# A change to a kernel

A Trainium2 kernel in raw Bass. Each change is traced through the code before it is run; then its result is given, and at the end why.

## The inputs

From the reference program:

~~~python
kernel_name = 'mk_seq_preln_d1_jaxref_r8_5503c7'
~~~

The reference program's inputs, by name, type and shape:

~~~text
L0_attn_x: float32 [8, 512, 256]
L0_attn_Wq: float32 [256, 256]
L0_attn_Wk: float32 [256, 256]
L0_attn_Wv: float32 [256, 256]
L0_attn_Wo: float32 [256, 256]
L0_attn_lambda_q1: float32 [8]
L0_attn_lambda_k1: float32 [8]
L0_attn_lambda_q2: float32 [8]
L0_attn_lambda_k2: float32 [8]
L0_attn_gamma: float32 [16]
L0_ffn_w1: float32 [682, 256]
L0_ffn_w3: float32 [682, 256]
L0_ffn_w2: float32 [256, 682]
~~~

## The kernel

This version passes the check below. Parts that the changes do not touch are left out, as marked.

~~~python
from contextlib import ExitStack
import numpy as np
import concourse.bass as bass
from concourse import mybir
F32, BF16, F16 = mybir.dt.float32, mybir.dt.bfloat16, mybir.dt.float16
ALU = mybir.AluOpType
ACT = mybir.ActivationFunctionType
AX = mybir.AxisListType
B, T, E = 8, 512, 256
H, HD = 16, 8
VD = 2 * HD
P = 128
NT = T // P
EC = E // P
HIDDEN = int(2 * E * 4 / 3)
HB = 114
NB = -(-HIDDEN // HB)
HPAD = HB * NB
QUADS = 2 * H // 4
SLOTS = 8
ROWS = 32
BLOCK = ROWS // (HD // 2)
SHIFT_ROW = 6
LAMBDA_INIT = 0.8 - 0.6 * float(np.exp(-0.3 * 12))
EPS = 1e-5
ROOT_VD = float(VD) ** 0.5
SQUARE_MAX = 2.0 ** 62 * (1 - 2.0 ** -20)
MEAN_MAX = 2.0 ** 124 * (1 - 2.0 ** -18)
SCALE = HD ** -0.5
HALF_SUM = 2.0 ** 15
ROW_SUM = 2.0 ** 9
SHIFT_UNIT = 2.0 ** 14
FLOOR = 1e-30
PASSES = ((0, 0), (0, 1), (1, 0))
Q_BLOCKS = ((0, 1, 2), (2, 1, 1))
K_BLOCKS = ((0, 2, 2), (1, 1, 1))
PV_SLOTS = (0, 2, 4, 6)
TILES = 16 * QUADS
S_BANKS = [n % 3 for n in range(TILES - 1)] + [1]
JOBS = {}
def _place(t, *job):
    JOBS.setdefault(t, []).append(job)
X1T_LAG = 1
AT_LAG = 2
X1T_AT = (7, 8)
QK_AT = (9, 11, 13, 15)
AT_AT = (18, 19)
OP_AT = (21, 23)
X2T_AT = (31, 33)
A_AT = (35, 39, 43, 47, 53, 59)
B_AT = (37, 41, 45, 51, 55, 61)
DN_AT = (3, 4, 5, 6)
V_AT = (29, 62)
LN1_AT = (1, 3, 4)
LN2_AT = (23, 27, 28)
ROPE_AT = {13: (0, 6), 18: (6, 11), 20: (11, 14), 24: (14, 16)}
CAST_AT = {18: (0, 1), 24: (2, 3)}
for _c in range(EC):
    _place(X1T_AT[_c], "pre", "X1T", _c)
for _j, _t in enumerate(QK_AT):
    _place(_t, "pre", "QK", _j)
for _h in range(2):
    _place(V_AT[_h], "pre", "V", _h)
for _k in range(QUADS):
    _place(8 * _k + 1, "att", "OT", _k)
    _place(8 * _k + 2, "att", "MT", _k)
for _n in range(2):
    _place(AT_AT[_n], "post", "AT", _n)
    _place(OP_AT[_n], "post", "OP", _n)
    _place(X2T_AT[_n], "post", "X2T", _n)
for _m in range(NB):
    _place(A_AT[_m], "post", "A", _m)
    _place(B_AT[_m], "post", "B", _m)
for _n in range(NT):
    _place(DN_AT[_n], "down", "DN", _n)
LAST_JOBS = {}
for _t, _jobs in JOBS.items():
    for _cat, _name, _n in _jobs:
        _t2 = {"A": 35 + 2 * _n, "B": 37 + 2 * _n, "DN": 14 + _n}.get(_name, _t)
        LAST_JOBS.setdefault(_t2, []).append((_cat, _name, _n))
def jobs_at(t, i):
    return (LAST_JOBS if i == B else JOBS).get(t, ())
ORDER = [job for t in sorted(JOBS) for job in JOBS[t]]
BANK = {job[1:]: n % 2 for n, job in enumerate(ORDER)}
PRE_USED = {("X1T", c): c for c in range(EC)} | {("QK", j): 2 + j for j in range(4)} | {("V", h): 6 + h for h in range(2)}
POST_USED = ({("AT", n): n for n in range(2)} | {("OP", n): 2 + n for n in range(2)} | {("X2T", n): 4 + n for n in range(2)}
             | {("A", m): 6 + 2 * m for m in range(NB)} | {("B", m): 7 + 2 * m for m in range(NB)})
NPRE, NPOST = len(PRE_USED), len(POST_USED)
def job_batch(cat, name, k, i):
    if cat == "pre":
        return i + 1, k
    if cat == "post":
        return i - 1, k
    if cat == "down":
        return i - 2, k
    if name == "OT":
        return (i, k - 2) if k >= 2 else (i - 1, k + 6)
    return (i, k + 1) if k < 7 else (i + 1, 0)
def wait(eng, sem, value):
    if value > 0:
        eng.wait_ge(sem, value)
def build(nc, x, wqk, wv, wo, w1, w3, w2, rope, ident_in, pads, lam_in, gamma_in, out):
    with ExitStack() as ctx:
        def sb(name, shape, dt):
            return ctx.enter_context(nc.sbuf_tensor(name, shape, dt))
        def pb(name, shape, dt):
            return ctx.enter_context(nc.psum_tensor(name, shape, dt))
        def sem(name):
            return ctx.enter_context(nc.semaphore(name))
        scratch = [nc.dram_tensor(f"stack_{s}", [2 * H, ROWS, T], F16).ap() for s in "qk"]
        ident = sb("ident", [P, P], F32)
        identh = sb("identh", [P, P], F16)
        ones = sb("ones", [P, P], F32)
        minus_half = sb("minus_half", [P, 8], F32)
        eps = sb("eps", [P, 8], F32)
        wqk_parts = sb("wqk_parts", [P, 2, EC, 4, P], F16)
        wv_parts = sb("wv_parts", [P, 2, EC, E], F16)
        wo_parts = sb("wo_parts", [P, 2, EC, E], F16)
        unscale = sb("unscale", [P, 4], F32)
        upscale = sb("upscale", [P, 4], F32)
        qk_l1 = sb("qk_l1", [P, 2], F32)
        exp_scale = sb("exp_scale", [P, 1], F32)
        t13 = sb("t13", [P, 2, EC, HPAD], F16)
        t2 = sb("t2", [HB, NB, E], F16)
        cos_sin = sb("cos_sin", [P, 2, T], F32)
        gcol = sb("gcol", [P, 1], F32)
        lam_v = sb("lam_v", [P, 4, HD], F32)
        lam_p = sb("lam_p", [P, 2, HD], F32)
        lam_s = sb("lam_s", [P, 2], F32)
        lam_e = sb("lam_e", [P, 2], F32)
        neg_lam = sb("neg_lam", [P, 1], F32)
        abs_sums = sb("abs_sums", [P, 5], F32)
        scales = sb("scales", [P, 3], F32)
        half = sb("half", [P, 3], F32)
        neg_half = sb("neg_half", [P, 3], F32)
        s13 = sb("s13", [P, 1], F32)
        out_scale = sb("out_scale", [P, 1], F32)
        q_stack = sb("q_stack", [P, QUADS, T], F16)
        k_stack = sb("k_stack", [P, QUADS, T], F16)
        probs = sb("probs", [P, 2, NT, 4, T], F32)
        v_sb = sb("v_sb", [P, 2, NT, H, VD + 1], F32)
        x_pre = sb("x_pre", [P, NT, E], F32)
        x_res = sb("x_res", [P, NT, E], F32)
        x1n = sb("x1n", [P, NT, E], F32)
        g = x1n[0:HB].rearrange("p (a n) e -> p a (n e)", a=2)
        xhT = sb("xhT", [P, 2, EC, T], F16)
        raw = sb("raw", [P, 4, T], F32)
        roped_even = sb("roped_even", [P, 2, T], F32)
        rope_tmp = sb("rope_tmp", [P, T], F32)
        parts = sb("parts", [P, 2, 2, 2, T], F16)
        row_max = sb("row_max", [P, 2, NT, 4], F32)
        max_parts = sb("max_parts", [P, NT, 4, 2], F16)
        max_rows = sb("max_rows", [8, 2, T], F16)
        o_sb = sb("o_sb", [P, T], F32)
        o_recip = sb("o_recip", [P, NT, 4], F32)
        o_scaled = sb("o_scaled", [P, 2, NT, 4, VD], F32)
        o_mul = sb("o_mul", [P, NT, 2, VD], F32)
        o_diff = sb("o_diff", [P, NT, 2, VD], F32)
        o_sq = sb("o_sq", [P, NT, 2, VD], F32)
        o_sum = sb("o_sum", [P, 8, VD // 2], F32)
        o_ms = sb("o_ms", [P, 8], F32)
        o_in = sb("o_in", [P, 8], F32)
        o_rms = sb("o_rms", [P, 8], F32)
        o_rms_in = sb("o_rms_in", [P, 8], F32)
        attn = sb("attn", [P, NT, E], F32)
        attnT = sb("attnT", [P, EC, T], F32)
        attn_parts = attnT[:, :, :].rearrange("p c t -> p (c t)").bitcast(F16).rearrange("p (a c t) -> p a c t", a=2, c=EC)
        x2 = sb("x2", [P, NT, E], F32)
        x2n = attnT[:, :, :].rearrange("p c (n e) -> p (c n) e", e=E)
        stats = [sb(f"stats{n}", [P, NT, 6], F32) for n in (1, 2)]
        mean_var = [sb(f"mean_var{n}", [P, NT, 2], F32) for n in (1, 2)]
        var_eps = [sb(f"var_eps{n}", [P, NT], F32) for n in (1, 2)]
        neg_mean = [sb(f"neg_mean{n}", [P, NT], F32) for n in (1, 2)]
        rstd = [sb(f"rstd{n}", [P, NT], F32) for n in (1, 2)]
        x2T = sb("x2T", [P, 2, EC, T], F16)
        th = x_res[0:HB].rearrange("p (a n) e -> p a (n e)", a=2)
        gate = sb("gate", [HB, T], F32)
        gT = sb("gT", [HB, 2, NB, T], F16)
        late = probs[:, 1].rearrange("p c s t -> p (c s t)")
        w13_raw = late[:, 0:2 * EC * HPAD].rearrange("p (w c h) -> p w c h", w=2, c=EC)
        w2_raw = late[0:HB, 2 * EC * HPAD:2 * EC * HPAD + NB * E].rearrange("p (m e) -> p m e", m=NB)
        below = late[:, 2 * EC * HPAD + NB * E:2 * EC * HPAD + NB * E + NB * E]
        raw_at = 2 * EC * HPAD + 2 * NB * E
        wqk_raw = late[:, raw_at:raw_at + EC * 4 * P].rearrange("p (c j m) -> p c j m", c=EC, j=4)
        wv_raw = late[:, raw_at + EC * 4 * P:raw_at + EC * 4 * P + EC * E].rearrange("p (c e) -> p c e", c=EC)
        wo_raw = late[:, raw_at + EC * 4 * P + EC * E:raw_at + EC * 4 * P + 2 * EC * E].rearrange("p (c e) -> p c e", c=EC)
        st_bank = [pb(f"st{n}", [P, T], F32) for n in range(2)]
        s_bank = [pb(f"s{n}", [P, T], F32) for n in range(3)]
        o_bank = pb("o_bank", [P, T], F32)
# ... lines 190 to 220 left out
        pre_used, mt_used, ot_used, post_used, down_used = (
            sem(n) for n in ("pre_used", "mt_used", "ot_used", "post_used", "down_used"))
        exp_done = sem("exp_done")
        o_copied = sem("o_copied")
        cast_done = sem("cast_done")
        x2h_done = sem("x2h_done")
        tanh_done = sem("tanh_done")
        ghi_done = sem("ghi_done")
        s_used = sem("s_used")
        max_hi = sem("max_hi")
        max_split = sem("max_split")
        seen = sem("seen")
        o_recip_done = sem("o_recip_done")
        o_step = sem("o_step")
        o_rms_done = sem("o_rms_done")
        o_masked = sem("o_masked")
        o_norm = sem("o_norm")
        ln_step = [sem(f"ln_step{n}") for n in (1, 2)]
        ln_center = [sem(f"ln_center{n}") for n in (1, 2)]
        ln_rstd = [sem(f"ln_rstd{n}") for n in (1, 2)]
        ln_out = [sem(f"ln_out{n}") for n in (1, 2)]
        rope_step = sem("rope_step")
        first_rope = sem("first_rope")
        glo_done = sem("glo_done")
        QK_READY = 2
        OUT_STEPS = 10
        CASTS, ROPE = 4, 16
        def rope_count(b, n):
            return ROPE * (b - 1) + 2 + n
        def job_used(name, n, b):
            if name == "OT":
                return ot_used, 8 * b + n + 1
            if name == "MT":
                return mt_used, 8 * b + n + 1
            if name == "DN":
                return down_used, NT * b + n + 1
            if (name, n) in PRE_USED:
                return pre_used, NPRE * b + PRE_USED[name, n] + 1
            return post_used, NPOST * b + POST_USED[name, n] + 1
        def max_slot(m, j):
            return 2 * (1 - m % 2) + j
        def runs(cat, name, k, att, pre, post, down):
            if cat == "pre":
                return pre
            if cat == "post":
                return post
            if cat == "down":
                return down
            if name == "OT":
                return att if k >= 2 else post
            return att if k < 7 else pre
        def job_bank(name, m, b):
            if b == B - 1:
                if name == "X2T":
                    return s_bank[1 + m]
                return (st_bank + s_bank)[(2 * m + "AB".index(name)) % 5]
            return d_bank[BANK[name, m]]
        x_v = x.rearrange("b (n p) e -> b p n e", p=P)
        out_v = out.rearrange("b (n p) e -> b p n e", p=P)
        block = ctx.enter_context(nc.Block())
        @block.sync
        def _(sp):
            def load_x(b, dst, done):
                sp.dma_start(dst[:, :, :], x_v[b]).then_inc(done, 16)
            def write_part(side, part):
                rows = scratch[side].rearrange("h (f c a) t -> (h f) c (a t)", c=BLOCK // 2, a=2)
                first, step, count = (Q_BLOCKS, K_BLOCKS)[side][part]
                src = parts[:, side, part].rearrange("p a t -> p (a t)")
                sp.dma_start(rows[:, first:first + step * (count - 1) + 1:step],
                             src.unsqueeze(1).to_broadcast([P, count, 2 * T])).then_inc(scr_written, 16)
            def write_parts(side, b):
                if side == 0:
                    for q in range(QUADS):
                        wait(sp, stack_loaded[q], 32 * b)
                sp.wait_ge(rope_step, rope_count(b, 8 if side == 0 else 16))
                for part in range(2):
                    write_part(side, part)
            def load_stack(b, q):
                if q == 0:
                    sp.wait_ge(scr_written, 64 * b + 64)
                if q == QUADS - 1:
                    wait(sp, st_ready, 128 * b)
                for side, dst in enumerate((q_stack, k_stack)):
                    src = scratch[side].rearrange("(g s) r t -> g (s r) t", s=4)
                    sp.dma_start(dst[:, q, :], src[q]).then_inc(stack_loaded[q], 16)
            def load_shift(b, q):
                sp.wait_ge(mt_used, 8 * b + q + 1)
                for slot in range(4):
                    row = ROWS * slot + SHIFT_ROW
                    sp.dma_start(q_stack[row:row + 2, q, :],
                                 max_rows[2 * slot:2 * slot + 2, q % 2, :]).then_inc(shift_loaded[q % 2], 16)
            def iteration(i, att, pre, post, down):
                if pre and not post:
                    sp.wait_ge(ln_out[0], 4)
                if pre:
                    load_x(i + 1, x_pre, ld_x)
                if att and post:
                    load_stack(i, 7)
                if post:
                    wait(sp, post_used, NPOST * (i - 1))
                    load_x(i - 1, x_res, ld_xres)
                for k in range(QUADS):
                    if down and k == 1:
                        sp.wait_ge(down_used, NT * (i - 1))
                        sp.dma_start(out_v[i - 2], x2[:, :, :]).then_inc(out_stored, 16)
                    if att and k < 7:
                        load_shift(i, k + 1)
                    if pre:
                        if k == 2:
                            write_parts(0, i + 1)
                        if k == 3:
                            write_parts(1, i + 1)
                        if k == 4:
                            for q in range(4):
                                load_stack(i + 1, q)
                        if k == 5:
                            load_stack(i + 1, 4)
                        if k == 6:
                            load_stack(i + 1, 5)
                        if k == 7:
                            load_shift(i + 1, 0)
                if pre:
                    load_stack(i + 1, 6)
            load_x(0, x_pre, ld_x)
            sp.dma_start(ident[:, :], ident_in).then_inc(ld_w["ident"], 16)
            sp.dma_start(wqk_raw, wqk.rearrange("(c p) j m -> p c j m", p=P)).then_inc(ld_w["qk"], 16)
            sp.dma_start(cos_sin[:, :, :], rope.rearrange("a p t -> p a t")).then_inc(ld_w["rope"], 16)
            sp.dma_start(lam_v[:, :, :], lam_in.partition_broadcast(P)).then_inc(ld_w["small"], 16)
            sp.dma_start(gcol[:, :], gamma_in).then_inc(ld_w["small"], 16)
            for w, src in enumerate((w1, w3)):
                sp.dma_start(w13_raw[:, w], src.rearrange("(c p) h -> p c h", p=P)).then_inc(ld_w["tern"], 16)
            sp.dma_start(w2_raw, w2.rearrange("(m p) e -> p m e", p=HB)).then_inc(ld_w["tern"], 16)
            sp.dma_start(wv_raw, wv.rearrange("(c p) e -> p c e", p=P)).then_inc(ld_w["vo"], 16)
            sp.dma_start(wo_raw, wo.rearrange("(c p) e -> p c e", p=P)).then_inc(ld_w["vo"], 16)
            for side in range(2):
                spare = scratch[side].rearrange("h (f r) t -> h f (r t)", r=BLOCK)[:, :, SHIFT_ROW * T:]
                sp.dma_start(spare, pads[side:side + 1].to_broadcast([2 * H, HD // 2, (BLOCK - SHIFT_ROW) * T])
                             ).then_inc(ld_w["pads"], 16)
            for done, value, side, part in ((cast_done, 2, 0, 0), (cast_done, 4, 1, 0), (rope_step, 2, 0, 1),
                                            (first_rope, 14, 1, 1)):
                sp.wait_ge(done, value)
                write_part(side, part)
            sp.wait_ge(ld_w["pads"], 32)
            for q in range(QUADS):
                load_stack(0, q)
            load_shift(0, 0)
            iteration(0, True, True, False, False)
            iteration(1, True, True, True, False)
            for i in range(2, B - 1):
                iteration(i, True, True, True, True)
            iteration(B - 1, True, False, True, True)
            iteration(B, False, False, True, True)
            iteration(B + 1, False, False, False, True)
            sp.wait_ge(out_stored, 16 * B)
        @block.tensor
        def _(pe):
            last_on_bank = {}
            def take_bank(name, n, b):
                if name in ("X2T", "A", "B") and b == B - 1:
                    if (name, n) == ("X2T", 0):
                        pe.wait_ge(exp_done, 128 * B)
                        pe.wait_ge(s_used, 128 * B)
                    job = 2 * n + "AB".index(name) if name in "AB" else 0
                    if job >= 5:
                        pe.wait_ge(post_used, NPOST * b + POST_USED["AB"[(job - 5) % 2], (job - 5) // 2] + 1)
                    return job_bank(name, n, b)
                bank = BANK[name, n if name not in ("OT", "MT") else job_slot[name, n]]
                if bank in last_on_bank:
                    s, v = job_used(*last_on_bank[bank])
                    wait(pe, s, v)
                last_on_bank[bank] = (name, n, b)
                return d_bank[bank]
            job_slot = {("OT", q): (q + 2) % 8 for q in range(8)} | {("MT", q): (q - 1) % 8 for q in range(8)}
            def transposed_scores(b, q, m):
                if m == 0:
                    sem_q = shift_loaded[q % 2]
                    pe.wait_ge(sem_q, 256 * b + 64 * (q // 2) + 64)
                chunk, pair = m // 2, m % 2
                for j in range(2):
                    wait(pe, exp_done, 128 * b + 16 * q + 2 * m + j - 1)
                    rows = slice(ROWS * (2 * pair + j), ROWS * (2 * pair + j) + ROWS)
                    pe.matmul(st_bank[j][:, :], k_stack[rows, q, chunk * P:chunk * P + P],
                              q_stack[rows, q, :], start=True, stop=True).then_inc(st_ready, 1)
            def scores(b, q, m):
                if m == 0:
                    pe.wait_ge(stack_loaded[q], 32 * b + 32)
                tile = m // 2
                for j in range(2):
                    n = 16 * q + 2 * m + j
                    back = next(d for d in range(1, 7) if S_BANKS[(n - d) % TILES] == S_BANKS[n])
                    wait(pe, s_used, 128 * b + n - back + 1)
                    rows = slice(ROWS * max_slot(m, j), ROWS * max_slot(m, j) + ROWS)
                    pe.matmul(s_bank[S_BANKS[n]][:, :], q_stack[rows, q, tile * P:tile * P + P],
                              k_stack[rows, q, :], start=True, stop=True).then_inc(s_ready, 1)
            def values(b, q, c):
                pe.wait_ge(exp_done, 128 * b + 16 * q + 4 * c + 4)
                if q == 0 and c == 0:
                    pe.wait_ge(pre_used, NPRE * b + NPRE)
                if c == 0:
                    wait(pe, o_copied, 8 * b + q)
                for slot in range(4):
                    head = 2 * q + slot // 2
                    mm = pe.matmul(o_bank[32 * slot:32 * slot + VD + 1, :], v_sb[:, b % 2, c, head, :],
                                   probs[:, q % 2, c, slot, :], start=(c == 0), stop=(c == NT - 1))
                mm.then_inc(pv_done, 1)
            def transpose_tiles(d, src, idn):
                for n in range(NT):
                    t = pe.transpose(d[:, n * P:n * P + P], src(n), idn)
                return t
            def dense(name, n, b):
                d = take_bank(name, n, b)
                if name == "X1T":
                    pe.wait_ge(ln_out[0], 4 * b + 4)
                    transpose_tiles(d, lambda t: x1n[:, t, n * P:n * P + P], ident[:, :]).then_inc(pre_ready, 1)
                elif name == "QK":
                    pe.wait_ge(pre_used, NPRE * b + QK_READY)
                    for c in range(EC):
                        for w, a in PASSES:
                            mm = pe.matmul(d[:, :], wqk_parts[:, w, c, n, :], xhT[:, a, c, :],
                                           start=(c == 0 and (w, a) == PASSES[0]), stop=(c == EC - 1 and (w, a) == PASSES[-1]))
                    mm.then_inc(pre_ready, 1)
                elif name == "V":
                    for t in range(2 * n, 2 * n + 2):
# ... lines 444 to 474 left out
                elif name in "AB":
# ... lines 476 to 481 left out
                    mm.then_inc(post_ready, 1)
                elif name == "DN":
                    for m in range(NB):
                        if n == 0:
# ... lines 486 to 489 left out
                    mm.then_inc(down_ready, 1)
            def iteration(i, att, pre, post, down):
                for t in range(8 * QUADS):
                    k, m = t // 8, t % 8
                    if att:
                        transposed_scores(i, k, m)
                    if k + 2 < QUADS and att:
                        scores(i, k + 2, m)
                    if k + 2 >= QUADS and pre:
                        scores(i + 1, k + 2 - QUADS, m)
                    if m in PV_SLOTS and (att if k else post):
                        values(*((i, k - 1) if k else (i - 1, QUADS - 1)), PV_SLOTS.index(m))
                    for cat, name, n in jobs_at(t, i):
                        if runs(cat, name, n, att, pre, post, down):
                            b, q = job_batch(cat, name, n, i)
                            dense(name, q, b)
# ... lines 506 to 513 left out
            for j in range(4):
                pe.wait_ge(qk_split, 2 if j < 2 else 4)
                dense("QK", j, 0)
            pe.wait_ge(abs_done, 6)
# ... lines 518 to 537 left out
        def _(act):
            def exps(b, q, m):
                chunk, pair = m // 2, m % 2
                for j in range(2):
                    n = 2 * m + j
                    act.wait_ge(st_ready, 128 * b + 16 * q + n + 1)
                    act.activation(probs[:, q % 2, chunk, 2 * pair + j, :], st_bank[j][:, :], ACT.Exp,
                                   scale=exp_unit).then_inc(exp_done, 1)
            def copy_x1T(b, c):
                act.wait_ge(pre_ready, NPRE * b + PRE_USED["X1T", c] + 1)
                act.copy(xhT[:, 0, c, :], d_bank[BANK["X1T", c]][:, :]).then_inc(xh_high, 1)
            def copy_raw(b, j):
                act.wait_ge(pre_ready, NPRE * b + PRE_USED["QK", j] + 1)
                if b > 0:
                    act.wait_ge(rope_step, rope_count(b, 0))
                act.copy(raw[:, j, :], d_bank[BANK["QK", j]][:, :]).then_inc(pre_used, 1)
            def copy_v(b, h):
                act.wait_ge(pre_ready, NPRE * b + PRE_USED["V", h] + 1)
                wait(act, pv_done, 32 * (b - 1))
                act.activation(v_sb[:, b % 2, 2 * h:2 * h + 2, :, 0:VD],
                               d_bank[BANK["V", h]][:, :].rearrange("p (n h e) -> p n h e", n=2, h=H), ACT.Copy,
                               scale=unscale[:, 0:1]).then_inc(pre_used, 1)
            def copy_o(b, q):
                act.wait_ge(pv_done, 32 * b + 4 * q + 4)
                wait(act, ot_ready, 8 * b + q)
                act.copy(o_sb[:, :], o_bank[:, :]).then_inc(o_copied, 1)
            def copy_max_rows(b, q):
                act.wait_ge(mt_ready, 8 * b + q + 1)
                if q >= 2:
                    act.wait_ge(shift_loaded[q % 2], 256 * b + 64 * (q // 2))
                else:
                    wait(act, shift_loaded[q % 2], 256 * b)
                d16 = d_bank[BANK["MT", (q - 1) % 8]][:, :].bitcast(F16)
                act.copy(max_rows[:, q % 2, :], d16[0:8, 0:T]).then_inc(mt_used, 1)
            def cast_part(b, n):
                side, a = n // 2, n % 2
                src = roped_even[:, side, :] if a == 0 else raw[:, 2 * side + 1, :]
                if n == 0:
                    wait(act, scr_written, 64 * b)
                if b == 0:
                    act.wait_ge(first_rope, 6 * side + 6)
                else:
                    act.wait_ge(rope_step, rope_count(b, 8 * side + 6))
                act.copy(parts[:, side, 0, a, :], src).then_inc(cast_done, 1)
            def copy_attnT(b, c):
                act.wait_ge(post_ready, NPOST * b + POST_USED["AT", c] + 1)
                act.copy(attn_parts[:, 0, c, :], d_bank[BANK["AT", c]][:, :]).then_inc(attn_high, 1)
            def x2_high(b, c):
                act.wait_ge(post_ready, NPOST * b + POST_USED["X2T", c] + 1)
                act.copy(x2T[:, 0, c, :], job_bank("X2T", c, b)[:, :]).then_inc(x2h_done, 1)
            def tanh(b, m):
                act.wait_ge(post_ready, NPOST * b + POST_USED["A", m] + 1)
                if m >= 2:
                    act.wait_ge(post_used, NPOST * b + POST_USED["A", m - 2] + 1)
                act.activation(th[:, m % 2, :], job_bank("A", m, b)[0:HB, :], ACT.Tanh,
                               scale=half[0:HB, 0:1]).then_inc(tanh_done, 1)
            def g_high(b, m):
                act.wait_ge(post_used, NPOST * b + POST_USED["B", m] + 1)
                act.copy(gT[:, 0, m, :], g[:, m % 2, :]).then_inc(ghi_done, 1)
            def iteration(i, att, pre, post, down):
                for t in range(8 * QUADS):
                    k, m = t // 8, t % 8
                    if m == 3 and (att if k < 7 else pre):
                        copy_max_rows(*job_batch("att", "MT", k, i))
                    if m == 7 and (att if k else post):
                        copy_o(*((i, k - 1) if k else (i - 1, QUADS - 1)))
                    for cat, name, n in jobs_at(t - 1, i):
                        if not runs(cat, name, n, att, pre, post, down):
                            continue
                        if name == "X1T":
                            copy_x1T(i + 1, n)
                        elif name == "QK":
                            copy_raw(i + 1, n)
                        elif name == "V":
                            copy_v(i + 1, n)
                        elif name == "AT":
                            copy_attnT(i - 1, n)
                        elif name == "X2T":
                            x2_high(i - 1, n)
                        elif name == "A":
                            tanh(i - 1, n)
                    if att:
                        if t == SLOTS and i == 0:
                            act.wait_ge(ternary, 3)
                            act.wait_ge(vo_split, 4)
                        exps(i, k, m)
                    if pre:
                        for n in CAST_AT.get(t, ()):
                            cast_part(i + 1, n)
                    for cat, name, n in jobs_at(t - 1, i):
                        if name == "B" and post:
                            g_high(i - 1, n)
            act.wait_ge(ld_w["qk"], 16)
# ... lines 631 to 654 left out
        def _(dve):
            def row_maxima(b, q, m):
                for j in range(2):
                    dve.wait_ge(s_ready, 128 * b + 16 * q + 2 * m + j + 1)
                    dve.tensor_reduce(row_max[:, q % 2, m // 2, max_slot(m, j):max_slot(m, j) + 1], s_bank[S_BANKS[16 * q + 2 * m + j]][:, :], AX.X,
                                      ALU.max).then_inc(s_used, 1)
            def split_max_high(b, q):
                dve.wait_ge(s_used, 128 * b + 16 * q + 16)
                wait(dve, mt_ready, 8 * b + q)
                dve.tensor_scalar(max_parts[:, :, :, 0], row_max[:, q % 2], -1.0 / SHIFT_UNIT, None,
                                  ALU.mult).then_inc(max_hi, 1)
            def split_max_low(b, q):
                dve.wait_ge(max_hi, 8 * b + q + 1)
                dve.scalar_tensor_tensor(out=max_parts[:, :, :, 1], in0=row_max[:, q % 2], scalar=-1.0 / SHIFT_UNIT,
                                         in1=max_parts[:, :, :, 0], op0=ALU.mult,
                                         op1=ALU.subtract).then_inc(max_split, 1)
            def o_view(q):
                return d_bank[BANK["OT", (q + 2) % 8]][:, :].rearrange("p (n s e) -> p n s e", n=NT, s=4)
            def out_recip(b, q):
                dve.wait_ge(ot_ready, 8 * b + q + 1)
                wait(dve, ot_used, 8 * b + q)
                dve.reciprocal(o_recip[:, :, :], o_view(q)[:, :, :, VD]).then_inc(o_recip_done, 1)
            def out_scale_heads(b, q):
                dve.wait_ge(o_recip_done, 8 * b + q + 1)
                wait(dve, o_step, OUT_STEPS * (8 * b + q - 2) + 2)
                dve.tensor_tensor(o_scaled[:, q % 2], o_view(q)[:, :, :, 0:VD],
                                  o_recip[:, :, :].unsqueeze(3).to_broadcast([P, NT, 4, VD]), ALU.mult).then_inc(ot_used, 1)
            def ln_stats(s, src, b, tiles=range(NT)):
                for n in tiles:
                    dve.bn_stats(stats[s][:, n, :], src[:, n, :]).then_inc(ln_step[s], 1)
            def ln_stats_written(s, b):
                wait(dve, ln_out[s], 4 * b)
                dve.wait_ge(ln_step[s], 8 * b + 4)
            def ln_aggregate(s, b):
                for n in range(NT):
                    dve.bn_aggr(mean_var[s][:, n, :], stats[s][:, n, :]).then_inc(ln_step[s], 1)
            def xh_low(b, c):
                dve.wait_ge(xh_high, 2 * b + c + 1)
                dve.tensor_tensor(xhT[:, 1, c, :], d_bank[BANK["X1T", c]][:, :], xhT[:, 0, c, :],
                                  ALU.subtract).then_inc(pre_used, 1)
            def attn_low(b, c):
                dve.wait_ge(attn_high, 2 * b + c + 1)
                dve.tensor_tensor(attn_parts[:, 1, c, :], d_bank[BANK["AT", c]][:, :], attn_parts[:, 0, c, :],
                                  ALU.subtract).then_inc(post_used, 1)
            def residual(b, h):
                dve.wait_ge(post_ready, NPOST * b + POST_USED["OP", h] + 1)
                if h == 0:
                    dve.wait_ge(ld_xres, 16 * b + 16)
                    wait(dve, out_stored, 16 * b)
                dve.scalar_tensor_tensor(out=x2[:, 2 * h:2 * h + 2, :],
                                         in0=d_bank[BANK["OP", h]][:, :].rearrange("p (n e) -> p n e", n=2),
                                         scalar=unscale[:, 1:2], in1=x_res[:, 2 * h:2 * h + 2, :], op0=ALU.mult,
                                         op1=ALU.add).then_inc(post_used, 1)
            def x2_low(b, c):
                dve.wait_ge(x2h_done, 2 * b + c + 1)
                dve.tensor_tensor(x2T[:, 1, c, :], job_bank("X2T", c, b)[:, :], x2T[:, 0, c, :],
                                  ALU.subtract).then_inc(post_used, 1)
            def gate_a(b, m):
                dve.wait_ge(post_used, NPOST * b + POST_USED["A", m])
                dve.wait_ge(tanh_done, NB * b + m + 1)
                dve.scalar_tensor_tensor(out=gate[:, :], in0=th[:, m % 2, :], scalar=1.0,
                                         in1=job_bank("A", m, b)[0:HB, :], op0=ALU.add,
                                         op1=ALU.mult).then_inc(post_used, 1)
            def gate_b(b, m):
                dve.wait_ge(post_used, NPOST * b + POST_USED["A", m] + 1)
                dve.wait_ge(post_ready, NPOST * b + POST_USED["B", m] + 1)
                wait(dve, glo_done, NB * b + max(m - 1, 0))
                dve.scalar_tensor_tensor(out=g[:, m % 2, :], in0=gate[:, :], scalar=0.125,
                                         in1=job_bank("B", m, b)[0:HB, :], op0=ALU.mult,
                                         op1=ALU.mult).then_inc(post_used, 1)
            def finish(b, n):
                dve.wait_ge(down_ready, NT * b + n + 1)
                dve.scalar_tensor_tensor(out=x2[:, n, :], in0=d_bank[BANK["DN", n]][:, 0:E], scalar=out_scale[:, 0:1],
                                         in1=x2[:, n, :], op0=ALU.mult, op1=ALU.add).then_inc(down_used, 1)
            def iteration(i, att, pre, post, down):
                for t in range(8 * QUADS):
                    k, m = t // 8, t % 8
                    if att if k < 7 else pre:
                        b, q = job_batch("att", "MT", k, i)
                        if m == 0:
                            split_max_high(b, q)
                        if m == 1:
                            split_max_low(b, q)
                    if m == 2 and (att if k >= 2 else post):
                        out_recip(*job_batch("att", "OT", k, i))
                        out_scale_heads(*job_batch("att", "OT", k, i))
                    if pre:
                        if t == LN1_AT[0]:
                            dve.wait_ge(ld_x, 16 * (i + 1) + 16)
                        if LN1_AT[0] <= t < LN1_AT[0] + 2:
                            ln_stats(0, x_pre, i + 1, [2 * (t - LN1_AT[0]), 2 * (t - LN1_AT[0]) + 1])
                        if t == LN1_AT[1]:
                            ln_aggregate(0, i + 1)
                        for cat, name, n in jobs_at(t - X1T_LAG, i):
                            if name == "X1T":
                                xh_low(i + 1, n)
                    if post:
                        for cat, name, n in jobs_at(t - AT_LAG, i):
                            if name == "AT":
                                attn_low(i - 1, n)
                        for h in range(2):
                            if t == OP_AT[h] + 1:
                                residual(i - 1, h)
                            if t == OP_AT[h] + 2:
                                dve.wait_ge(post_used, NPOST * (i - 1) + POST_USED["OP", h] + 1)
                                ln_stats(1, x2, i - 1, [2 * h, 2 * h + 1])
                        if t == LN2_AT[1]:
                            ln_aggregate(1, i - 1)
                        for cat, name, n in jobs_at(t - 2, i):
                            if name == "X2T":
                                x2_low(i - 1, n)
                            if name == "A":
                                gate_a(i - 1, n)
                        for cat, name, n in jobs_at(t - 1, i):
                            if name == "B":
                                gate_b(i - 1, n)
                    if down:
                        for cat, name, n in jobs_at(t - 1, i):
                            if name == "DN":
                                finish(i - 2, n)
                    if t == LN1_AT[1] - 1 and pre:
                        ln_stats_written(0, i + 1)
                    if t == LN2_AT[1] - 1 and post:
                        ln_stats_written(1, i - 1)
                    if k + 2 < QUADS and att:
                        row_maxima(i, k + 2, m)
                    if k + 2 >= QUADS and pre:
                        row_maxima(i + 1, k + 2 - QUADS, m)
# ... lines 783 to 799 left out
            def split_high(rawv, high, n, done):
                dve.tensor_scalar(high, rawv, upscale[:, n:n + 1], None, ALU.mult).then_inc(done, 1)
            def split_low(rawv, high, low, n, done):
                dve.scalar_tensor_tensor(out=low, in0=rawv, scalar=upscale[:, n:n + 1], in1=high, op0=ALU.mult,
                                         op1=ALU.subtract).then_inc(done, 1)
# ... lines 805 to 852 left out
            for a in range(2):
                v = roped_even[:, 1, :] if a == 0 else raw[:, 3, :]
                dve.wait_ge(cast_done, 2 + a + 1)
                dve.tensor_tensor(parts[:, 1, 1, a, :], v, parts[:, 1, 0, a, :], ALU.subtract).then_inc(first_rope, 1)
# ... lines 857 to 878 left out
                                             (w2_raw.rearrange("p m e -> p (m e)"), t2[:, :, :].rearrange("p m e -> p (m e)")))):
                rows, n = rawv.shape
                wait(dve, ternary, w)
                dve.tensor_scalar(below[0:rows, 0:n], rawv, neg_half[0:rows, w:w + 1], None, ALU.is_lt).then_inc(setup, 1)
                dve.wait_ge(setup, 6 + w)
                dve.scalar_tensor_tensor(out=dst, in0=rawv, scalar=half[0:rows, w:w + 1], in1=below[0:rows, 0:n],
                                         op0=ALU.is_gt, op1=ALU.subtract).then_inc(ternary, 1)
            split_high(wo_raw, wo_parts[:, 0], 1, vo_split)
            dve.wait_ge(vo_split, 3)
            split_low(wo_raw, wo_parts[:, 0], wo_parts[:, 1], 1, vo_split)
            for m in range(SLOTS):
                row_maxima(0, 0, m)
            split_max_high(0, 0)
            split_max_low(0, 0)
            for m in range(SLOTS):
                row_maxima(0, 1, m)
            iteration(0, True, True, False, False)
            iteration(1, True, True, True, False)
            for i in range(2, B - 1):
                iteration(i, True, True, True, True)
            iteration(B - 1, True, False, True, True)
            iteration(B, False, False, True, True)
            iteration(B + 1, False, False, False, True)
        @block.gpsimd
        def _(pool):
            def rope_ops(b, first, last):
                for n in range(first, last):
                    pool.wait_ge(rope_step, rope_count(b, n))
                    rotate_and_split(b, n)
            def rotate_and_split(b, n):
                cos, sin = cos_sin[:, 0, :], cos_sin[:, 1, :]
                for side, base in ((0, 0), (1, 8)):
                    even, odd, rot = raw[:, 2 * side, :], raw[:, 2 * side + 1, :], roped_even[:, side, :]
                    if n == base:
                        pool.wait_ge(pre_used, NPRE * b + PRE_USED["QK", 2 * side + 1] + 1)
                        return pool.tensor_tensor(rot, even, cos, ALU.mult).then_inc(rope_step, 1)
                    if n == base + 1:
                        return pool.tensor_tensor(rope_tmp[:, :], odd, sin, ALU.mult).then_inc(rope_step, 1)
                    if n == base + 2:
                        return pool.tensor_tensor(rot, rot, rope_tmp[:, :], ALU.subtract).then_inc(rope_step, 1)
                    if n == base + 3:
                        return pool.tensor_tensor(even, even, sin, ALU.mult).then_inc(rope_step, 1)
                    if n == base + 4:
                        return pool.tensor_tensor(odd, odd, cos, ALU.mult).then_inc(rope_step, 1)
                    if n == base + 5:
                        return pool.tensor_tensor(odd, even, odd, ALU.add).then_inc(rope_step, 1)
                side, a = n // 8, n % 2
                v = roped_even[:, side, :] if a == 0 else raw[:, 2 * side + 1, :]
                pool.wait_ge(cast_done, CASTS * b + 2 * side + a + 1)
                pool.tensor_tensor(parts[:, side, 1, a, :], v, parts[:, side, 0, a, :], ALU.subtract).then_inc(rope_step, 1)
            def wait_apart(sem, value):
                pool.wait_ge(sem, value)
                pool.sem_inc(seen, 1)
            def layer_norm(s, src, dst, b):
                pool.wait_ge(ln_step[s], 8 * b + 8)
                pool.tensor_tensor(var_eps[s][:, :], mean_var[s][:, :, 1], eps[:, 0:NT], ALU.add).then_inc(ln_center[s], 1)
                pool.tensor_scalar(neg_mean[s][:, :], mean_var[s][:, :, 0], -1.0, None, ALU.mult).then_inc(ln_center[s], 1)
                pool.wait_ge(ln_center[s], 2 * b + 2)
                pool.tensor_tensor(rstd[s][:, :], var_eps[s][:, :], minus_half[:, 0:NT], ALU.pow).then_inc(ln_rstd[s], 1)
                if s == 0:
                    wait(pool, pre_ready, NPRE * (b - 1) + 2)
                    wait(pool, glo_done, NB * (b - 2))
                wait_apart(ln_rstd[s], b + 1)
                for n in range(NT):
                    pool.tensor_scalar(dst[:, n, :], src[:, n, :], neg_mean[s][:, n:n + 1], rstd[s][:, n:n + 1],
                                       ALU.add, ALU.mult).then_inc(ln_out[s], 1)
            def out_normalise(b, q):
                step = OUT_STEPS * (8 * b + q)
                heads = o_scaled[:, q % 2].rearrange("p n (a j) e -> p n a j e", j=2)
                squares = o_sq[:, :, :, :].rearrange("p n a e -> p (n a) e")
                if q == 0 and b == 0:
                    pool.wait_ge(lam_done, 2)
                wait_apart(ot_used, 8 * b + q + 1)
                pool.tensor_scalar(o_mul[:, :, :, :], heads[:, :, :, 1], neg_lam[:, 0:1], None, ALU.mult).then_inc(o_step, 1)
                pool.wait_ge(o_step, step + 1)
                pool.tensor_tensor(o_diff[:, :, :, :], heads[:, :, :, 0], o_mul[:, :, :, :], ALU.add).then_inc(o_step, 1)
                wait_apart(o_step, step + 2)
                pool.tensor_scalar(o_sq[:, :, :, :], o_diff[:, :, :, :], SQUARE_MAX, -SQUARE_MAX, ALU.min,
                                   ALU.max).then_inc(o_step, 1)
                pool.wait_ge(o_step, step + 3)
                pool.tensor_tensor(o_sq[:, :, :, :], o_sq[:, :, :, :], o_sq[:, :, :, :], ALU.mult).then_inc(o_step, 1)
                pool.wait_ge(o_step, step + 4)
                pool.tensor_tensor(o_sum[:, :, :], squares[:, :, 0:8], squares[:, :, 8:16], ALU.add).then_inc(o_step, 1)
                pool.wait_ge(o_step, step + 5)
                pool.tensor_tensor(o_sum[:, :, 0:4], o_sum[:, :, 0:4], o_sum[:, :, 4:8], ALU.add).then_inc(o_step, 1)
                pool.wait_ge(o_step, step + 6)
                pool.tensor_tensor(o_sum[:, :, 0:2], o_sum[:, :, 0:2], o_sum[:, :, 2:4], ALU.add).then_inc(o_step, 1)
                pool.wait_ge(o_step, step + 7)
                pool.tensor_tensor(o_sum[:, :, 0], o_sum[:, :, 0], o_sum[:, :, 1], ALU.add).then_inc(o_step, 1)
                pool.wait_ge(o_step, step + 8)
                pool.tensor_tensor(o_ms[:, :], o_sum[:, :, 0], eps[:, :], ALU.add).then_inc(o_step, 1)
                pool.wait_ge(o_step, step + 9)
                pool.tensor_tensor(o_rms[:, :], o_ms[:, :], minus_half[:, :], ALU.pow).then_inc(o_step, 1)
                pool.tensor_scalar(o_in[:, :], o_ms[:, :], MEAN_MAX, ROOT_VD, ALU.is_lt, ALU.mult).then_inc(o_masked, 1)
                pool.wait_ge(o_step, step + 10)
                pool.wait_ge(o_masked, 8 * b + q + 1)
                pool.tensor_tensor(o_rms_in[:, :], o_rms[:, :], o_in[:, :], ALU.mult).then_inc(o_rms_done, 1)
                if q == 0:
                    wait(pool, post_ready, NPOST * (b - 1) + POST_USED["AT", 1] + 1)
                pool.wait_ge(o_rms_done, 8 * b + q + 1)
                pool.tensor_tensor(attn[:, :, q * 2 * VD:(q + 1) * 2 * VD].rearrange("p n (a e) -> p n a e", a=2),
                                   o_diff[:, :, :, :],
                                   o_rms_in[:, :].rearrange("p (n a) -> p n a", a=2).unsqueeze(3).to_broadcast([P, NT, 2, VD]),
                                   ALU.mult).then_inc(o_norm, 1)
            def g_low(b, m):
                pool.wait_ge(ghi_done, NB * b + m + 1)
                pool.tensor_tensor(gT[:, 1, m, :], g[:, m % 2, :], gT[:, 0, m, :], ALU.subtract).then_inc(glo_done, 1)
            def iteration(i, att, pre, post, down):
                for t in range(8 * QUADS):
                    k = t // 8
                    if t % 8 == 5 and (att if k >= 2 else post):
                        out_normalise(*job_batch("att", "OT", k, i))
                    if pre and t == LN1_AT[2]:
                        layer_norm(0, x_pre, x1n, i + 1)
                    if pre and t in ROPE_AT:
                        rope_ops(i + 1, *ROPE_AT[t])
                    if post and t == LN2_AT[2]:
                        layer_norm(1, x2, x2n, i - 1)
                    for cat, name, n in jobs_at(t - 2, i):
                        if name == "B" and post:
                            g_low(i - 1, n)
            pool.wait_ge(consts, 6)
            layer_norm(0, x_pre, x1n, 0)
            for a in range(2):
                v = roped_even[:, 0, :] if a == 0 else raw[:, 1, :]
                pool.wait_ge(cast_done, a + 1)
                pool.tensor_tensor(parts[:, 0, 1, a, :], v, parts[:, 0, 0, a, :], ALU.subtract).then_inc(rope_step, 1)
            iteration(0, True, True, False, False)
            iteration(1, True, True, True, False)
            for i in range(2, B - 1):
                iteration(i, True, True, True, True)
            iteration(B - 1, True, False, True, True)
            iteration(B, False, False, True, True)
            iteration(B + 1, False, False, False, True)
def rope_tables():
    angle = (1.0 / np.float32(1250) ** np.linspace(0.0, 1.0, HD // 2, dtype=np.float32)).astype(np.float32)
    freqs = np.arange(T, dtype=np.float32)[:, None] * angle
    rows = np.tile(freqs.T, (2 * H, 1)).astype(np.float32)
    return np.stack([np.cos(rows), np.sin(rows)]).astype(np.float32)
def kernel(**inputs):
    import concourse.bacc as bacc
    from concourse.bass_utils import run_bass_kernel_spmd
    a = {k: np.asarray(v) for k, v in inputs.items()}
    def rotary_pairs(w):
        return w.reshape(2 * H, HD // 2, 2, E).transpose(3, 2, 0, 1).reshape(E, 2, P)
    def pad_hidden(w):
        return np.concatenate([w, np.zeros((HPAD - HIDDEN,) + w.shape[1:], w.dtype)])
    pads = np.zeros((2, HD // 2, BLOCK - SHIFT_ROW, T), np.float16)
    pads[1, 0, 0:2] = SHIFT_UNIT
    pads = pads.reshape(2, HD // 2, -1)
    arrays = {
        "x": a["L0_attn_x"],
        "wqk": np.concatenate([rotary_pairs(a["L0_attn_Wq"]), rotary_pairs(a["L0_attn_Wk"])], axis=1),
        "wv": a["L0_attn_Wv"].T, "wo": a["L0_attn_Wo"].T,
        "w1": pad_hidden(a["L0_ffn_w1"]).T, "w3": pad_hidden(a["L0_ffn_w3"]).T, "w2": pad_hidden(a["L0_ffn_w2"].T),
        "rope": rope_tables(), "ident": np.eye(P, dtype=np.float32), "pads": pads,
        "lam": np.stack([a["L0_attn_lambda_q1"], a["L0_attn_lambda_k1"], a["L0_attn_lambda_q2"], a["L0_attn_lambda_k2"]]),
        "gamma": np.tile(a["L0_attn_gamma"], P // VD).reshape(P, 1),
    }
    arrays = {f"in_{k}": np.ascontiguousarray(v) for k, v in arrays.items()}
    nc = bacc.Bacc("TRN2", target_bir_lowering=False, num_devices=1)
    args = [nc.dram_tensor(k, v.shape, mybir.dt.from_np(v.dtype), kind="ExternalInput").ap() for k, v in arrays.items()]
    out = nc.dram_tensor("out", (B, T, E), F32, kind="ExternalOutput").ap()
    build(nc, *args, out)
    r = run_bass_kernel_spmd(nc, [arrays], core_ids=[0])
    return r.results[0]["out"]
~~~

## The check

Each version is built for the chip and then run in the instruction-level simulator with its race detector on. The run must end, and the outputs must be finite and agree with the reference within bounds. A version can fail by a data race, a semaphore race, a deadlock, NaN or inf, wrong values, a read of memory that it has not written, or a refusal by the build. The simulator fills memory that was never written with NaN and refuses most reads of bytes that still belong to an earlier tile. The race detector takes semaphore waits and drains, with what follows from them, as order. Queue order serves between TensorE's matmuls and transposes, except in the row-tile case below; on another engine it does not order a compute instruction's write after an earlier compute instruction's read, whatever the distance. It also counts as data races, when nothing orders them, two engines on one PSUM bank and 32-partition quadrant, reads included; two matmuls from different row tiles of one tiling mode into one bank and quadrant; and two Pool instructions in which different Q7 cores both read or both write the same 16 partitions, the cores being counted from each operand's start partition. A wait on an engine's compute instruction covers its earlier compute instructions. Most reads of SBUF or PSUM bytes last written under another tensor's name are refused, padding included.

## Change 1, to the kernel above

~~~diff
--- before.py
+++ after.py
@@ -42,19 +42,19 @@
     JOBS.setdefault(t, []).append(job)
 X1T_LAG = 1
 AT_LAG = 2
-X1T_AT = (7, 8)
-QK_AT = (9, 11, 13, 15)
-AT_AT = (18, 19)
-OP_AT = (21, 23)
-X2T_AT = (31, 33)
-A_AT = (35, 39, 43, 47, 53, 59)
-B_AT = (37, 41, 45, 51, 55, 61)
-DN_AT = (3, 4, 5, 6)
-V_AT = (29, 62)
+X1T_AT = (8, 10)
+QK_AT = (13, 15, 19, 21)
+AT_AT = (16, 18)
+OP_AT = (23, 27)
+X2T_AT = (34, 36)
+A_AT = (39, 43, 47, 51, 55, 59)
+B_AT = (41, 45, 49, 53, 57, 61)
+DN_AT = (3, 5, 7, 11)
+V_AT = (29, 31)
 LN1_AT = (1, 3, 4)
-LN2_AT = (23, 27, 28)
-ROPE_AT = {13: (0, 6), 18: (6, 11), 20: (11, 14), 24: (14, 16)}
-CAST_AT = {18: (0, 1), 24: (2, 3)}
+LN2_AT = (25, 30, 31)
+ROPE_AT = {16: (0, 6), 22: (6, 11), 24: (11, 14), 32: (14, 16)}
+CAST_AT = {23: (0, 1), 31: (2, 3)}
 for _c in range(EC):
     _place(X1T_AT[_c], "pre", "X1T", _c)
 for _j, _t in enumerate(QK_AT):
@@ -76,7 +76,7 @@
 LAST_JOBS = {}
 for _t, _jobs in JOBS.items():
     for _cat, _name, _n in _jobs:
-        _t2 = {"A": 35 + 2 * _n, "B": 37 + 2 * _n, "DN": 14 + _n}.get(_name, _t)
+        _t2 = {"A": 38 + 2 * _n, "B": 40 + 2 * _n, "DN": 11 + _n}.get(_name, _t)
         LAST_JOBS.setdefault(_t2, []).append((_cat, _name, _n))
 def jobs_at(t, i):
     return (LAST_JOBS if i == B else JOBS).get(t, ())
@@ -328,9 +328,8 @@
                     if pre:
                         if k == 2:
                             write_parts(0, i + 1)
-                        if k == 3:
+                        if k == 4:
                             write_parts(1, i + 1)
-                        if k == 4:
                             for q in range(4):
                                 load_stack(i + 1, q)
                         if k == 5:
@@ -986,7 +985,7 @@
             def iteration(i, att, pre, post, down):
                 for t in range(8 * QUADS):
                     k = t // 8
-                    if t % 8 == 5 and (att if k >= 2 else post):
+                    if t % 8 == 3 and (att if k >= 2 else post):
                         out_normalise(*job_batch("att", "OT", k, i))
                     if pre and t == LN1_AT[2]:
                         layer_norm(0, x_pre, x1n, i + 1)
~~~

### Trace

1. The hunks.
- Hunk 1 moves the slots of X1T, QK, AT, OP, X2T, A, B, DN, V, LN2, ROPE and CAST. `ORDER` and `BANK` are therefore recomputed over the two `d_bank` PSUM banks. The semaphores concerned include pre_used, post_used, down_used, mt_used, ot_used, rope_step and cast_done.
- Hunk 2 moves the A, B and DN slots of iteration B.
- Hunk 3 moves `write_parts(1, i + 1)` on the SP queue from k=3 to k=4, ahead of the stack loads.
- Hunk 4 moves `out_normalise` on Pool from slot 5 to slot 3 of each quad.

2. The new `ORDER`, with its slots: OT0 1, MT0 2, DN0 3, DN1 5, DN2 7, X1T0 8, OT1 9, X1T1 10, MT1 10, DN3 11, QK0 13, QK1 15, AT0 16, OT2 17, MT2 18, AT1 18, QK2 19, QK3 21, OP0 23, OT3 25, MT3 26, OP1 27, V0 29, V1 31, OT4 33, MT4 34, X2T0 34, X2T1 36, A0 39, OT5 41, B0 41, MT5 42, A1 43, B1 45, A2 47, OT6 49, B2 49, MT6 50, A3 51, B3 53, A4 55, OT7 57, B4 57, MT7 58, A5 59, B5 61. That is 46 jobs, so parity carries into the next iteration. X1T0 is job 5 and X1T1 is job 7, so both now sit on bank 1.

3. Does a consumer still use the right bank, and can PE wait for ever? `take_bank` waits for `job_used(*last_on_bank[bank])`, and consumers index the same `BANK`. In a middle iteration each job waits for the job two earlier. Some tight cases:
- X1T1 at 10 needs xh_low(0), DVE slot 9, after the ACT copy at 9.
- MT1 at 10 needs out_scale_heads at the head of DVE slot 10, which needs only OT1.
- DN3 at 11 needs xh_low(1) at DVE 11, after the ACT copy at 11.
- MT2 and AT1 at 18 need attn_low(0) and out_scale_heads in DVE slot 18, both ahead of that slot's `row_maxima`.
- QK2 at 19 needs the MT2 copy at ACT 19.
- B0 at 41 needs gate_a(0) at DVE 41, after tanh at ACT 40; B2 and B4 repeat this at 49 and 57.

None of these consumers needs a later PE job. The next iteration's OT0 needs gate_a(5) at 61, and MT0 needs gate_b(5) at 62.

4. Iterations with missing jobs. In iteration 0, X1T0 follows MT0 on bank 1, X1T1 follows X1T0, and MT5 at 42 follows OT5, released at DVE 42. In iteration B-1, MT1 follows OT1 and AT0 follows MT1. All close, because the wait is on the last actual user. In the setup the second X1T waits for xh_low(0,0). The setup lines of PE, ACT and DVE are partly left out, so their interleaving is not judged here.

5. Do the counted semaphores keep their order? `PRE_USED` goes X1T, QK, V, matching slots 8 to 31. `QK_READY` separates the DVE increments from the ACT ones. `post_used` is incremented by DVE only: 18, 20, 24, 28, 36, 38, then 41, 42, 45, 46, up to 61, 62. This agrees with `POST_USED`.

6. Iteration B. The order within a list follows dictionary insertion order; slot 41 exists (OT5) before 39. The lists are: 38 A0; 40 B0, A1; 42 B1, A2; 44 B2, A3; 46 B3, A4; 48 B4, A5; 50 B5. So B always precedes the next A. DVE runs gate_a(0) at 40, gate_b(0) at 41, gate_a(1) at 42. X2T at 34 and 36 precede them, with x2_low at 36 and 38. The bank reuse wait from job 5 on names A0's use, then B0's, in this same order. DN at 11 to 14 finishes at 12 to 15, before residual at 24.

7. Could the rope chain deadlock? Pool at 16 runs n=0..5 after `PRE_USED["QK", 1]`, copied at ACT 16. Pool at 22 runs n=6, 7 and waits for the casts at ACT 23. Those casts wait for `rope_count(b, 6)`, met by slot 16. Then n=8 needs QK3, copied at ACT 22. Slot 24 runs n=11..13. Casts 2 and 3 at ACT 31 wait for `rope_count(b, 14)`, which slot 24 meets. Slot 32 runs the last two. Pool thus blocks on ACT one slot ahead, but ACT 23 and PE up to 23 need nothing from Pool after slot 11. No cycle.

8. SP. At k=2, `write_parts(0)` waits for n=7, finished around ACT 23; the shift for quad 3 was issued before it. At k=3, shift 4 waits for the MT3 copy at ACT 27 and is needed at PE 32. At k=4, shift 5 waits for ACT 35 and comes before `write_parts(1)`, which waits for Pool 32. Stack loads 0..3 follow and wait for `64 * b + 64`; PE needs the first of them at 48. Do they overwrite a stack still being read? Shift 5's wait on mt_used implies MT4 at PE 34, after the quad 3 scores at 31. The Trainium skill states that matmuls complete in program order, so those reads are over. The scratch write is covered by side 0's `stack_loaded` waits.

9. Moved out_normalise. Pool 8k+3 waits for ot_used from DVE 8k+2, fed by PE 8k+1. Quad 7 of batch i-1 runs at slot 11, before AT0 at 16. Quad 0 of batch i runs at 19 and waits for `POST_USED["AT", 1] + 1`, PE 18, before it writes `attn`. The next quad's write of `o_diff` follows `o_step, step + 1`, whose instruction is younger than the last read, so that reuse stays ordered. Slot 3 now precedes layer_norm at 4; neither needs the other.

10. LN2. Residuals at 24 and 28, statistics at 25 and 29. `ln_stats_written` stands in slot 29 after the statistics, aggregation at 30, Pool at 31. X2T0 is at 34. `x2n` overlays attn_parts, and its write follows residual 1, which waited for OP1's post_ready. X2T's own wait is among the lines left out, and unchanged.

11. V1, moved from 62 to 31. copy_v writes `v_sb[:, b % 2]` after `pv_done, 32 * (b - 1)`; with b=i+1 this means all values of batch i-1, the last issued at PE 6. Batch i reads the other half. The `g` overlay on x1n is first written at DVE 42, after X1T's reads (xh_low at 11). DN3 at 11 reads gT; g_high at 42 follows gate_b on DVE, which follows finish(3) at 12. `x2` is stored after down_used, and residual waits for out_stored. All closed.

12. Weighing. No printed line yields a race, a cycle or a stale read. The riskiest new access is X1T1 into the bank X1T0 just used, closed by `wait(pe, s, v)` on pre_used. What remains open is the hidden setup code, which might assume something about bank parity. The forecast is a pass.

Verdict before the run: it passes the check (chance of passing: 85 in 100).

### Result

The version passed the check. It also gave the right result on a Trainium2 chip.

## Why change 1 passed

A near version deadlocked:

~~~text
DeadlockException: Deadlock detected!
simulate(): machine quiescent with 53 timeline(s) still parked — deadlock:
  core 0 I-11973: parked on SemWait { wait: SyncWait { sync_type: semaphore, id: 145, ant_name: Some("post_ready"), wait_mode: sem_ge_imm, wait_value: Some(128), wait_reg: None }, receive_overhead_ns: 8 }
  core 0 I-15497: parked on SemWait { wait: SyncWait { sync_type: semaphore, id: 146, ant_name: Some("down_ready"), wait_mode: sem_ge_imm, wait_value: Some(27), wait_reg: None }, receive_overhead_ns: 7 }
[cut]
~~~

From that version to this one:

~~~diff
--- before.py
+++ after.py
@@ -77,5 +77,5 @@
 for _t, _jobs in JOBS.items():
     for _cat, _name, _n in _jobs:
-        _t2 = {"A": 38 + 2 * _n, "B": 40 + 2 * _n, "DN": 14 + _n}.get(_name, _t)
+        _t2 = {"A": 38 + 2 * _n, "B": 40 + 2 * _n, "DN": 11 + _n}.get(_name, _t)
         LAST_JOBS.setdefault(_t2, []).append((_cat, _name, _n))
 def jobs_at(t, i):
~~~

The place most likely to break is iteration B, where `LAST_JOBS` moves DN next to AT on the same banks. `BANK` puts DN0, DN2 and AT0 on bank 0, and DN1, DN3 and AT1 on bank 1. With `11 + _n`, DN runs in slots 11 to 14 and DVE runs `finish` in slots 12 to 15. AT0 at 16 and AT1 at 18 therefore wait in `take_bank` only for finishes already ahead in DVE order.

The near version's `14 + _n` put DN2 in slot 16. Slot 16's list holds AT0 first, since AT is placed before DN. DN2 then waited for AT0's release, `attn_low` at DVE 18, while DVE stood at 17 in `finish(6, 2)`, waiting for DN2. The message fits: `down_ready` 27 is 4*6 + 2 + 1. `post_ready` 128 is 18*7 + 1 + 1, likely `copy_attnT(7, 1)`, as PE never reached AT1.

The kernel before the change also had `14 + _n`, but AT stood at 18 and 19, after DN3 at 17. The deciding rule comes from the code: a bank wait must name a release that precedes, in its engine's order, any wait for the job being held back.

The trace in hindsight. The forecast was right, but the riskiest place was misjudged. Step 6 placed DN at 11 to 14 and `finish` at 12 to 15, which is what saves the version, yet compared them only with `residual` at 24, not with AT0 at 16 on DN2's bank. Step 12 named X1T1 instead; its bank wait is sound too.

Step 7 is false in "need nothing from Pool after slot 11": the casts at ACT 23 need `rope_count(b, 6)`, met by Pool slot 16. Its conclusion of no cycle stands. Step 3 is likewise too strong in "needs only OT1": `out_scale_heads` also waits on `o_step`, which Pool slot 59 of the iteration before meets, so its conclusion stands too. Step 4's reason, "the wait is on the last actual user", does not suffice by itself, since DN2's wait in the near version was on the last actual user as well.

Steps 4 and 10 rested partly on left-out lines. The pass settles step 4's setup doubt for this version: that interleaving does not deadlock.

To carry over. When jobs sharing two alternating PSUM banks are moved, also walk the special last-iteration list: for each job, check that the bank's previous user is released by its consumer engine before that engine waits for the new job.
